# Conditioned three-layer transformer: rotation, attention and MLP, routed experts last

A Trainium2 kernel in Tile, and a series of changes to it. Each change is traced through the code, then its result is given.

The kernel keeps the four samples of x in SBUF, forms one 64-by-64 matrix exponential per sample (a series of order 10, then 16 squarings), and adds the rotated projection to x. A loop of NB = 12 trips, one per layer and sample, runs attention in `attend`. Between attention steps it draws work from generators in `fill`: projection, normalisation, and the routing of layer 2. The last block gathers routed tokens and expert weights by indirect DMA, runs TILES tiles of 256 tokens, and adds the results to the output rows. PSUM is shared by the tags "mm" (three slots), "big" (two slots of two banks) and "acc" (one slot), and dependencies are tracked per tile in the order in which the code issues the accesses.

## The inputs

The reference program's inputs, by name, type and shape:

~~~text
x: float32 [4, 512, 288]
cond_1152: float32 [4, 288]
L0_cond_P: float32 [288, 64]
L0_cond_W: float32 [2016, 288]
L0_cond_b: float32 [2016]
L1_cond_W_qkv: float32 [288, 864]
L1_cond_b_qkv: float32 [864]
L1_cond_W_proj: float32 [288, 288]
L1_cond_b_proj: float32 [288]
L1_cond_W_fc1: float32 [288, 1152]
L1_cond_b_fc1: float32 [1152]
L1_cond_W_fc2: float32 [1152, 288]
L1_cond_b_fc2: float32 [288]
L1_cond_W_ada: float32 [288, 1728]
L1_cond_b_ada: float32 [1728]
L2_cond_w_qkv: float32 [288, 864]
L2_cond_b_qkv: float32 [864]
L2_cond_w_proj: float32 [288, 288]
L2_cond_b_proj: float32 [288]
L2_cond_qn_g: float32 [18]
L2_cond_qn_b: float32 [18]
L2_cond_kn_g: float32 [18]
L2_cond_kn_b: float32 [18]
L2_cond_w1: float32 [288, 1152]
L2_cond_b1: float32 [1152]
L2_cond_w2: float32 [1152, 288]
L2_cond_b2: float32 [288]
L2_cond_w_ada: float32 [288, 1728]
L2_cond_b_ada: float32 [1728]
L3_cond_w_adaln: float32 [288, 1728]
L3_cond_b_adaln: float32 [1728]
L3_cond_w_qkv: float32 [288, 864]
L3_cond_b_qkv: float32 [864]
L3_cond_w_proj: float32 [288, 288]
L3_cond_b_proj: float32 [288]
L3_cond_w_gate: float32 [288, 4]
L3_cond_w1: float32 [4, 288, 1152]
L3_cond_b1: float32 [4, 1152]
L3_cond_w2: float32 [4, 1152, 288]
L3_cond_b2: float32 [4, 288]
~~~

## The kernel

This version passes the check below. Parts that the changes do not touch are left out, as marked.

~~~python
import itertools
from contextlib import ExitStack
import concourse.bass as bass
import concourse.tile as tile
from concourse import mybir
from concourse._compat import with_exitstack
from concourse.masks import make_identity
F32 = mybir.dt.float32
U32 = mybir.dt.uint32
AF = mybir.ActivationFunctionType
ALU = mybir.AluOpType
AX = mybir.AxisListType
PSUM = bass.MemoryType.PSUM
B, T, C = 4, 512, 288
NT = 4
KC, KP = 3, 96
KW, TAIL, STRIPS = 2, 32, 3
H, HD, HS = 16, 18, 32
VS = HD + 1
NG = 4
HP = 7
QP = HP * HD
QK = 2 * C
NQ = -(-QK // QP)
NO = -(-C // QP)
LO = C - (NO - 1) * QP
FF = 1152
NF = FF // 128
NE = 4
D = 64
NSK = D * (D - 1) // 2
SQUARINGS = 16
ORDER = 10
SCALE = HD ** -0.5
TS = 256
TILES = (2 * B * T + NE * (TS - 1)) // TS
EARLY = 5
HI = B * T // 128
XW = KW * 128 + STRIPS * TAIL
DIAG = 1e-30
@with_exitstack
def cond_seq_kernel(ctx: ExitStack, tc: tile.TileContext, a: dict, out: bass.AP):
# ... lines 43 to 45 left out
        def __init__(self, engine):
            self.engine = engine
        def __getattr__(self, name):
            f = getattr(self.engine, name)
            def call(*args, **kw):
                ins = f(*args, **kw)
                return tc.keep_in_program_order(ins) if pinned[0] else ins
            return call
# ... lines 54 to 57 left out
    const = ctx.enter_context(tc.tile_pool(name="const", bufs=1))
    wattn = ctx.enter_context(tc.tile_pool(name="wattn", bufs=2))
    wmlp = ctx.enter_context(tc.tile_pool(name="wmlp", bufs=1))
    work = ctx.enter_context(tc.tile_pool(name="work", bufs=2))
    mods = ctx.enter_context(tc.tile_pool(name="mods", bufs=1))
    ps = ctx.enter_context(tc.tile_pool(name="ps", bufs=2, space=PSUM))
    blocks = ctx.enter_context(ExitStack())
    fixed = blocks.enter_context(tc.tile_pool(name="fixed", bufs=1))
    def pmm(name):
        return ps.tile([128, 512], F32, tag="mm", name=name, bufs=3)
    def pbig(name):
        return ps.tile([128, 2, 512], F32, tag="big", name=name)
    def pacc(name):
        return ps.tile([128, 512], F32, tag="acc", name=name, bufs=1)
    def row(v):
        return v.rearrange("(o n) -> o n", o=1)
    hT = [const.tile([128, KW + 1, T], F32, name=f"hT{i}") for i in range(2)]
# ... lines 75 to 79 left out
    for b in range(B):
        xb = const.tile([128, NT, C], F32, name=f"x{b}")
        nc.scalar.dma_start(xb, a["x"][b].rearrange("(p j) c -> p j c", j=NT))
        x.append(xb)
    ident = const.tile([128, 128], F32, name="ident")
    make_identity(nc, ident)
    ones = const.tile([1, 128], F32, name="ones")
    nc.gpsimd.memset(ones, 1.0)
    eps6 = const.tile([128, 1], F32, name="eps6")
    nc.gpsimd.memset(eps6, 1e-6)
    eps5 = const.tile([128, 1], F32, name="eps5")
    nc.gpsimd.memset(eps5, 1e-5)
    varsel = const.tile([QP, HP, HD], F32, name="varsel")
# ... lines 93 to 98 left out
    scol = const.tile([QP, NQ], F32, name="scol")
# ... lines 100 to 102 left out
    def two_rows(t, c0, c1, w):
        return bass.AP(tensor=t.tensor, offset=t.offset + c0, ap=[[c1 - c0, 2], [t.ap[0][0], t.shape[0]], [1, w]])
    def kk(k):
        return KP + 1 if k == KC - 1 else KP
    def strip(i):
        return slice(i * TAIL, (i + 1) * TAIL)
    WA, WM = [], []
    def load(t, src):
        tc.keep_in_program_order(dma(t, src))
    def load_features(t, src):
        load(t[:, 0:KW, :], src[0:KW * 128].rearrange("(k p) n -> p k n", p=128))
        for i in range(STRIPS):
            load(t[strip(i), KW, :], src[KW * 128:])
    def load_attn(l, w_qkv, b_qkv, w_proj, b_proj):
        w_qkv, b_qkv, w_proj, b_proj = a[w_qkv], a[b_qkv], a[w_proj], a[b_proj]
        wqk = wattn.tile([128, KW + 1, QK], F32, tag="wqk", name=f"wqk{l}")
        load_features(wqk, w_qkv[:, 0:QK])
        wv = wattn.tile([128, KW + 1, C], F32, tag="wv", name=f"wv{l}")
        load_features(wv, w_qkv[:, QK:])
        brow = wattn.tile([1, QK], F32, tag="brow", name=f"brow{l}", bufs=1)
        load(brow, row(b_qkv[0:QK]))
        wp = wattn.tile([QP, NO, C], F32, tag="wp", name=f"wp{l}")
        nc.gpsimd.memset(wp[0:64, NO - 1, :], 0.0)
        bv = wattn.tile([QP, NO, 64], F32, tag="bv", name=f"bv{l}", bufs=1)
# ... lines 127 to 132 left out
    def to_columns(name, r):
# ... lines 134 to 137 left out
        t = const.tile([QP, NQ], F32, name=name)
# ... lines 139 to 142 left out
    def center_heads(l):
        wqk, brow = WA[l][0], WA[l][3]
        parts = wqk[:, 0:KW, :], wqk[0:STRIPS * TAIL, KW:, :]
        for i, t in enumerate([w.rearrange("p k (h d) -> p (k h) d", d=HD) for w in parts]
                              + [brow.rearrange("p (h d) -> p h d", d=HD)]):
            m = wattn.tile([t.shape[0], t.shape[1], 1], F32, tag=f"wmean{i}", name=f"wmean{i}", bufs=1)
            nc.vector.tensor_reduce(m, t, AX.X, ALU.add)
            nc.gpsimd.tensor_scalar_mul(m, m, -1.0 / HD)
            nc.gpsimd.tensor_add(t, t, m.to_broadcast(list(t.shape)))
    def projection_bias(l):
        wqk, wv, wp, brow, bv = WA[l]
        p = pmm(f"p_bv{l}")
        for m in range(NO):
            r = slice(0, QP if m < NO - 1 else LO)
            matmul(p[0:64, :C], bv[r, m, :], wp[r, m, :], start=(m == 0), stop=(m == NO - 1))
        vector.tensor_add(wp[0:64, NO - 1, :], wp[0:64, NO - 1, :], p[0:64, :C])
    def head_biases(l):
        QB[l] = to_columns(f"qkb{l}", WA[l][3])
        if l != 1:
            vector.tensor_mul(QB[l], QB[l], scol)
    QB = {}
    def load_mlp(l, w1, b1, w2, pool=None):
        w1, b1, w2 = (a[v] if isinstance(v, str) else v for v in (w1, b1, w2))
        pool = pool or wmlp
        t1 = pool.tile([128, KW + 1, FF], F32, tag="w1", name=f"w1_{l}")
        load_features(t1, w1)
        t4 = pool.tile([128, NF], F32, tag="b1", name=f"b1_{l}")
        load(t4, b1.rearrange("(f p) -> p f", p=128))
        t2 = pool.tile([128, NF, C], F32, tag="w2", name=f"w2_{l}")
        load(t2, w2.rearrange("(f p) n -> p f n", p=128))
        return t1, t2, t4
    EW = (KW + 1) * FF + NF * C + NF + C
    vw, mw = VS * H + HS - VS, 4 * HS
    store = [fixed.tile([128, max(EW, 2 * NG * T + NT * (vw + i * 2 * mw))], F32, name=f"store{i}") for i in range(2)]
    Q = [t[:, 0:NG * T].rearrange("p (g t) -> p g t", t=T) for t in store]
    K = [t[:, NG * T:2 * NG * T].rearrange("p (g t) -> p g t", t=T) for t in store]
    VW = [t[:, 2 * NG * T:2 * NG * T + NT * vw].rearrange("p (j n) -> p j n", n=vw) for t in store]
    V = [t[:, :, 0:VS * H].rearrange("p j (h r) -> p j h r", r=VS) for t in VW]
    ms = 2 * NG * T + NT * vw
    M = [store[1][:, ms + i * NT * mw:ms + (i + 1) * NT * mw].rearrange("p (j h r) -> p j h r", h=4, r=HS) for i in range(2)]
    rb = fixed.tile([QP, NO, T], F32, name="rb")
    oc = fixed.tile([QP, NO, T], F32, name="oc")
    rows = ctx.enter_context(tc.tile_pool(name="rows", bufs=1, space=bass.MemoryType.DRAM))
    zero_row = rows.tile([4, NG * T], F32, name="zero_row")
    one_row = rows.tile([4, NG * T], F32, name="one_row")
    etab = rows.tile([NE * 128, EW], F32, name="etab")
    xtab = rows.tile([B * T, XW + C], F32, name="xtab")
    mrow = rows.tile([3, B, C], F32, name="mrow")
# ... lines 191 to 210 left out
    scT = const.tile([KP + 1, KC, B], F32, name="scT")
# ... lines 212 to 217 left out
    gtab = rows.tile([6 * B, C], F32, name="gtab")
    btab = rows.tile([2, B, C], F32, name="btab")
    md = mods.tile([128, C], F32, name="md")
# ... lines 221 to 229 left out
    def borrow(i, name, p, n):
        shape, tag = (([128, KW + 1, FF], "w1"), ([128, NF, C], "w2"))[i]
        t = wmlp.tile(shape, F32, tag=tag, name=name)
        return t.rearrange("p k n -> p (k n)")[0:p, 0:n]
    def modulations(ns):
        for n in ns:
            l, half = divmod(n, 2)
            if half == 0:
                mt = mts[l] = const.tile([128, 4, KW + 1, B], F32, name=f"modT{l}")
                nc.gpsimd.memset(mt, 0.0)
            gr = mods.tile([B, C], F32, tag="gr", name=f"gr{n}")
            p = pmm(f"p_mod{n}")
            for k in range(KC):
                for s in range(3):
                    matmul(p[s * 32:s * 32 + B, :C], scT[0:kk(k), k, :],
                           was[n][0:kk(k), k, s * C:(s + 1) * C], start=(k == 0), stop=(k == KC - 1))
                yield 0.5
            for s in range(2):
                q = (2 * half + s) * 32
                scalar.copy(md[q:q + B], p[s * 32:s * 32 + B, :C])
            scalar.copy(gr, p[64:64 + B, :C])
            dma(gtab[n * B:(n + 1) * B], gr)
            if half and l < 2:
                br = mods.tile([B, C], F32, tag="br", name=f"br{l}")
                load(br, row(a[("L1_cond_b_fc2", "L2_cond_b2")[l]]).to_broadcast([B, C]))
                nc.gpsimd.tensor_mul(br, br, gr)
                dma(btab[l], br)
            if n == 5:
                sr = mods.tile([B, C], F32, tag="br", name="sr")
                scalar.activation(sr, p[32:32 + B, :C], AF.Copy, bias=1.0)
                dma(mrow.rearrange("s b c -> (s b) c")[0:B], md[64:64 + B])
                dma(mrow.rearrange("s b c -> (s b) c")[B:2 * B], sr)
                dma(mrow.rearrange("s b c -> (s b) c")[2 * B:], gr)
            if n + 2 < 6:
                load_ada(n + 2)
            if half:
                pt = pmm(f"p_modT{l}")
                for k in range(KW + 1):
                    w = 128 if k < KW else TAIL
                    transpose(pt[:w, k * 128:(k + 1) * 128], md[:, k * 128:k * 128 + w], ident)
                    for i in range(1 if k < KW else STRIPS):
                        scalar.copy(mts[l][i * TAIL:i * TAIL + w, :, k, :],
                                    pt[:w, k * 128:(k + 1) * 128].rearrange("p (s r) -> p s r", r=32)[:, :, :B])
                for s in (1, 3):
                    nc.gpsimd.tensor_scalar_add(mts[l][:, s], mts[l][:, s], 1.0)
                modT.append(mts[l])
                yield 0.6
    mts = {}
    def preload():
        tc.keep_in_program_order(nc.scalar.preload_act_table_set("natural_log_exp_and_others"))
    def to_featT(dst, b, src, scale, bias, strips):
        for k in range(KW + 1):
            p = pmm(f"p_t{b}_{k}")
# ... lines 283 to 289 left out
    with tc.tile_pool(name="l0", bufs=1) as l0, tc.tile_pool(name="l0w", bufs=2) as l0w, \
            tc.tile_pool(name="scratch", bufs=1, space=bass.MemoryType.DRAM) as scratch:
        zP = hT[1][:, 0:2, :]
        MT = hT[1][0:D, KW, 0:B * D]
        At = mods.tile([D, C], F32, name="At")
        X = l0.tile([D, 2 * D], F32, name="X")
        Wt = l0.tile([D, D], F32, name="Wt")
# ... lines 297 to 306 left out
        two = l0.tile([128, 128], F32, name="two")
        nc.gpsimd.tensor_scalar_mul(two, ident, 2.0)
        minus = l0.tile([D, D], F32, name="minus")
# ... lines 310 to 312 left out
        Fm = l0.tile([D, D], F32, name="Fm")
        Nm = l0.tile([D, D], F32, name="Nm")
        Rh = l0.tile([D, D], F32, name="Rh")
        Hs = l0.tile([D, D], F32, name="Hs")
        def to_all(name, i, src):
            p = pbig(name)[:D, 0, :src.shape[-1]]
            matmul(p, ident[:D, i:i + 1].to_broadcast([D, D]), src, start=True, stop=True)
            return p
        def gram_step(i):
            bc = to_all(f"g_bc{i}", i, X[:, i:i + D + 1])
            rn = l0w.tile([D, 1], F32, tag="rn", name=f"rn{i}")
# ... lines 324 to 329 left out
        def sign_step(i, bc):
# ... lines 331 to 334 left out
            st = l0w.tile([D, 4], F32, tag="st", name=f"st{i}")
# ... lines 336 to 341 left out
        def skew_and_exp():
            WT = [borrow(0, "WT0", KP, NSK + 1), borrow(1, "WT1", KP, NSK + 1),
                  l0.tile([KP + 1, NSK + 1], F32, name="WT2")]
# ... lines 345 to 349 left out
            for g in range(4):
                wr = l0w.tile([126, 4, C], F32, tag="wr", name=f"wr{g}")
# ... lines 352 to 372 left out
            vs = l0.tile([128, 504], F32, name="vs")
            vd = scratch.tile([B, NSK + 8], F32, name="vd")
            for q in range(4):
                r = slice(q * 32, q * 32 + B)
                scalar.copy(vs[r, :], pv[r, :504])
                load(vd[:, 1 + q * 504:1 + (q + 1) * 504], vs[r, :])
            up = l0.tile([D, B, D], F32, name="up")
            nc.gpsimd.memset(up, 0.0)
            for i in range(0, D, 2):
                c0, c1 = (r * (D - 1) - r * (r - 1) // 2 - r for r in (i, i + 1))
                j0 = 1 if i == 0 else 0
                w = D - j0
                load(up[i:i + 2, :, j0:], two_rows(vd, c0 + j0, c1 + j0, w))
            for n in range(2):
                load_ada(n)
            nc.gpsimd.affine_select(out=up, in_=up, compare_op=ALU.is_gt, fill=0.0, base=0,
                                    pattern=[[0, B], [1, D]], channel_multiplier=-1)
            yield
            while column[0] < 30:
                yield
                yield
            pt = pmm("p_up")
            for b in range(B):
                matmul(pt[:D, b * D:(b + 1) * D], up[:, b, :], ident[:D, :D], start=True, stop=True)
            yield
            S = l0.tile([128, 4, D], F32, name="S")
            Sf = S.rearrange("i m j -> i (m j)")
            for h in range(2):
                r = slice(h * D, (h + 1) * D)
                vector.tensor_sub(S[r, 0:2, :], up.rearrange("i (n h) j -> i h n j", h=2)[:, h],
                                  pt[:D, :B * D].rearrange("i (n h j) -> i h n j", h=2, j=D)[:, h])
            vector.tensor_scalar_mul(Sf[:, 2 * D:], Sf[:, :2 * D], -(0.5 ** SQUARINGS))
            vector.tensor_scalar_mul(Sf[:, :2 * D], Sf[:, :2 * D], 0.5 ** SQUARINGS)
            yield
            def products(name, left, right, twice=False):
                p = pacc(name)
                halves = [slice(h * D, (h + 1) * D) for h in range(2)]
                if twice:
                    for r in halves:
                        matmul(p[r, :4 * D], two[r, r], right[r].rearrange("i m j -> i (m j)"), start=True, stop=False)
                for m in range(4):
                    for r in halves:
                        matmul(p[r, m * D:(m + 1) * D], left[r, (m + 2) % 4, :], right[r, m, :],
                               start=not twice, stop=not twice or m == 3)
                return p[:, :4 * D]
            E = S
            for n in range(ORDER, 1, -1):
                p = products(f"p_ser{n}", S, E)
                E = l0w.tile([128, 4, D], F32, tag="E", name=f"ser{n}")
                yield
                vector.scalar_tensor_tensor(E.rearrange("i m j -> i (m j)"), p, 1.0 / n, Sf, ALU.mult, ALU.add)
                yield
            for n in range(SQUARINGS):
                p = products(f"p_sq{n}", E, E, twice=True)
                E2 = l0w.tile([128, 4, D], F32, tag="E", name=f"sq{n}")
                yield
                scalar.copy(E2.rearrange("i m j -> i (m j)"), p)
                yield
                E = E2
            Eb = l0.tile([D, B, D], F32, name="Eb")
            for b in range(B):
                scalar.copy(Eb[:, b, :], E[(b % 2) * D:(b % 2 + 1) * D, 2 + b // 2, :])
            Rm.append(Eb)
            yield
        def project_P():
            for n in range(2):
                xT = []
                for b in (2 * n, 2 * n + 1):
                    t = wattn.tile([128, KW + 1, QK], F32, tag="wqk", name=f"xT{b}")
# ... lines 442 to 460 left out
        def first_modulations():
            while column[0] < 41:
                yield
            for _ in modulations(range(2)):
                yield
                yield
# ... lines 467 to 470 left out
        for i in range(D):
# ... lines 472 to 474 left out
            if i == D - 1:
                dg = l0.tile([D, 3], F32, name="dg")
                junk = l0.tile([D, D], F32, name="junk")
# ... lines 478 to 497 left out
        Y = l0.tile([D, D], F32, name="Y")
# ... lines 499 to 502 left out
        RY = l0.tile([D, B * D], F32, name="RY")
# ... lines 504 to 508 left out
    def rotate(n):
        e = work.tile([128, C], F32, tag="gate", name=f"EU{n}")
        p = pmm(f"p_EU{n}")
        for h in range(2):
            m = slice((2 * n + h) * D, (2 * n + h + 1) * D)
            matmul(p[h * D:(h + 1) * D, :C], MT[:, m], At, start=True, stop=True)
        scalar.copy(e, p[:, :C])
        yield 0.6
        for h in range(2):
            r = slice(h * D, (h + 1) * D)
            for i in range(0, NT, 2):
                p = pbig(f"p_xr{2 * n + h}_{i}")
                for j in (i, i + 1):
                    matmul(p[:, j - i, :C], zP[r, n, j * 128:(j + 1) * 128], e[r], start=True, stop=True)
                    if n == 0 and h == 0:
                        xb = x[0][:, j, :]
                        vector.tensor_add(xb, p[:, j - i, :C], xb)
                        yield 0.3
                if n or h:
                    xb = x[2 * n + h][:, i:i + 2, :]
                    vector.tensor_add(xb, p[:, :, :C], xb)
                    yield 0.6
    NB, LOOK = 3 * B, 10
    def normalize(l, part, b, after=None):
        xn = []
        mv = work.tile([128, NT, 2], F32, tag="mv", name=f"mv{l}_{part}_{b}")
        for j in range(NT):
            while after is not None and (after, j) not in done:
                yield False
            s6 = work.tile([128, 6], F32, tag="s6", name=f"s6_{l}_{part}_{b}_{j}", bufs=4)
            vector.bn_stats(s6, x[b][:, j, :])
            vector.bn_aggr(mv[:, j, :], s6)
            yield True
        r = work.tile([128, 2, NT], F32, tag="rstd", name=f"rstd{l}_{part}_{b}")
        y, t, var = r[:, 0, :], r[:, 1, :], mv[:, :, 1]
        scalar.activation(y, var, AF.Ln, bias=eps6)
        scalar.activation(y, y, AF.Exp, scale=-0.5)
        yield True
        vector.scalar_tensor_tensor(t, var, 1e-6, y, ALU.add, ALU.mult)
        vector.tensor_mul(t, t, y)
        vector.tensor_scalar(t, t, -0.5, 1.5, ALU.mult, ALU.add)
        vector.tensor_mul(y, y, t)
        yield True
        for j in range(NT):
            t = work.tile([128, C], F32, tag="xn", name=f"xn{l}_{part}_{b}_{j}", bufs=8)
            vector.tensor_scalar(t, x[b][:, j, :], mv[:, j, 0:1], y[:, j:j + 1], ALU.subtract, ALU.mult)
            xn.append(t)
            yield True
        XN[l, part, b] = xn
    XN, done = {}, set()
    def layernorm(l, part, b, dst, norm):
        for _ in norm:
            pass
        for _ in to_featT(dst, b, XN.pop((l, part, b)), modT[l][:, 2 * part + 1], modT[l][:, 2 * part], 2 + part):
            yield 0.6
    def load_gates(n):
        l, b = divmod(n, B)
        GT[n] = []
        for part in range(2 if l < 2 else 1):
            t = work.tile([128, C], F32, tag="gate", name=f"gate{l}_{part}_{b}")
            r = (2 * l + part) * B + b
            load(t, gtab[r:r + 1].to_broadcast([128, C]))
            GT[n].append(t)
        if l < 2:
            t = work.tile([128, C], F32, tag="gb", name=f"gb{l}_{b}", bufs=1)
            load(t, btab[l, b:b + 1].to_broadcast([128, C]))
            GT[n].append(t)
    GT = {}
    def add_gated(l, part, b, j, src, g):
        t = work.tile([128, C], F32, tag="gated", name=f"gated{l}_{part}_{b}_{j}", bufs=3)
        vector.tensor_mul(t, src, g)
        nc.gpsimd.tensor_add(x[b][:, j, :], x[b][:, j, :], t)
    def hidden(pool, tag, bufs, l, b, h, w1, b1, func, between=lambda: None):
        gs = []
        for f0 in range(0, NF, 3):
            p = pbig(f"p_h{l}_{b}_{f0}")
            p = [p[:, 0, :], p[:, 1, :], pmm(f"p_h{l}_{b}_{f0 + 2}")]
            cols = [slice((f0 + i) * 128, (f0 + i + 1) * 128) for i in range(3)]
            for i in range(3):
                for k in range(KW):
                    matmul(p[i], w1[:, k, cols[i]], h[:, k, :], start=(k == 0), stop=False)
            for i in range(3):
                matmul(p[i], w1[strip(i), KW, cols[i]], h[strip(i), KW, :], start=False, stop=True)
            for i in range(3):
                f = f0 + i
                if f % 2 == 0:
                    t = pool.tile([128, 2, T], F32, tag=tag, name=f"hid{l}_{b}_{f}", bufs=bufs)
                scalar.activation(t[:, f % 2, :], p[i], func, bias=b1[:, f:f + 1])
                gs.append(t[:, f % 2, :])
            if f0 == 0:
                between()
        return gs
    def mlp_out(l, b, j, gs, w2):
        p = pmm(f"p_y{l}_{b}_{j}")
        for f in range(NF):
            matmul(p[:, :C], gs[f][:, j * 128:(j + 1) * 128], w2[:, f, :], start=(f == 0), stop=(f == NF - 1))
        return p[:, :C]
    def gather(t, tab, i):
        tc.keep_in_program_order(nc.gpsimd.indirect_dma_start(t, None, tab, bass.IndirectOffsetOnAxis(ap=i, axis=0)))
    def gather_weights(t):
        gather(store[t % 2][:, 0:EW], etab, widx[:, t:t + 1])
    def expert_tile(w):
        t1, t2, t3, t4 = 0, (KW + 1) * FF, (KW + 1) * FF + NF * C, (KW + 1) * FF + NF * C + NF
        return (w[:, t1:t2].rearrange("p (k n) -> p k n", n=FF), w[:, t2:t3].rearrange("p (f c) -> p f c", c=C),
                w[:, t3:t4], w[:, t4:t4 + C])
    def fill_table(part):
        e, part = divmod(part, 2)
        t1, t2, t3, t4 = expert_tile(etab[e * 128:(e + 1) * 128])
        w1 = a["L3_cond_w1"][e]
        if part == 0:
            for k in range(KW):
                load(t1[:, k], w1[k * 128:(k + 1) * 128])
            for i in range(128 // TAIL):
                load(t1[strip(i), KW], w1[KW * 128:])
        else:
            load(t2, a["L3_cond_w2"][e].rearrange("(f p) c -> p f c", p=128))
            load(t3, a["L3_cond_b1"][e].rearrange("(f p) -> p f", p=128))
            load(t4, row(a["L3_cond_b2"][e]).to_broadcast([128, C]))
    def wide(t, shape):
        return t.to_broadcast(shape)
    R = {}
    def prepare_routes():
        arena, at = borrow(0, "arena", 128, (KW + 1) * FF), [0]
        def tl(name, *dims):
            n = 1
            for d in dims:
                n *= d
            t = arena[:, at[0]:at[0] + n]
            at[0] += n
            names = [f"d{i}" for i in range(len(dims))]
            if len(dims) > 1:
                t = t.rearrange(f"p ({' '.join(names)}) -> p {' '.join(names)}", **{k: d for k, d in zip(names[1:], dims[1:])})
            R[name] = t
            return t
        def iota(t, base, pattern, mult):
            nc.gpsimd.iota(t, pattern=pattern, base=base, channel_multiplier=mult, allow_small_or_imprecise_dtypes=True)
# ... lines 645 to 673 left out
        vector.tensor_reduce(fl[:, 1:2], ge[:, 1::2], AX.X, ALU.add)
        high, isw, isid, last, isid3, room = (tl(n, 1) for n in ("high", "isw", "isid", "last", "isid3", "room"))
        vector.scalar_tensor_tensor(high, fl[:, 0:1], -16.0, part, ALU.mult, ALU.add)
        vector.scalar_tensor_tensor(isw, fl[:, 1:2], -2.0, fl[:, 0:1], ALU.mult, ALU.add)
        vector.tensor_scalar(isid, isw, -1.0, 1.0, ALU.mult, ALU.add)
        vector.tensor_scalar(last, fl[:, 1:2], NE - 1.0, None, ALU.is_equal)
        vector.tensor_mul(isid3, isid, last)
        vector.scalar_tensor_tensor(room, last, -1000.0, high, ALU.mult, ALU.add)
        tl("full", NE)
        nc.gpsimd.memset(tl("count", B * NT + 1, NE)[:, 0:1], 0.0)
        tl("table", 128)
        for name, dims in (("mods", (2, 2, C)), ("gt", (NT, NE, NE)), ("gte", (NT, NE, NE)), ("lg", (NT, NE)),
                           ("rank", (NT, NE)), ("m", (NT, NE)), ("mx", (NT, 1)), ("pos", (NT * NE,)),
                           ("above", (NT * NE, HI + 1)), ("lo", (NT * NE,)), ("hw", (NT * NE, 2, HI))):
            tl(name, *dims)
        for b in range(B):
            load(xtab[b * T:(b + 1) * T, XW:], mrow[2, b:b + 1].to_broadcast([T, C]))
    def load_mods(b):
        for i in range(2):
            load(R["mods"][:, b % 2, i], mrow[i, b:b + 1].to_broadcast([128, C]))
    def route(b):
        l, n16, h = 2, NT * NE, hT[1]
        held = pacc if b >= 2 else pmm
        xn = XN.pop((l, 1, b))
        shift, scale = R["mods"][:, b % 2, 0], R["mods"][:, b % 2, 1]
        for j in range(NT):
            vector.tensor_mul(xn[j], xn[j], scale)
            (nc.gpsimd if b < B - 1 else vector).tensor_add(xn[j], xn[j], shift)
            rows_j = xtab[b * T:(b + 1) * T].rearrange("(p j) c -> p j c", j=NT)[:, j]
            dma(rows_j[:, 0:C], xn[j])
            dma(rows_j[:, C:XW].rearrange("p (i t) -> p i t", t=TAIL),
                wide(xn[j][:, C - TAIL:].rearrange("p (o t) -> p o t", o=1), [128, STRIPS - 1, TAIL]))
            yield 0.6 if j < NT - 1 else 1.2
        for k in range(KW + 1):
            p = pmm(f"p_r{b}_{k}")
            w = 128 if k < KW else TAIL
            for j in range(NT):
# ... lines 711 to 785 left out
    def place(late):
# ... lines 787 to 789 left out
        small = work.tile([128, C], F32, tag="xn", name=f"places{late}", bufs=8)
# ... lines 791 to 832 left out
        sel = work.tile([128, C], F32, tag="xn", name=f"sel{late}", bufs=8)[:, 0:3 * ns].rearrange("p (s n) -> p s n", n=ns)
# ... lines 834 to 855 left out
    idx = const.tile([128, 2 * TILES], U32, name="idx")
    wt = const.tile([128, 2 * TILES], F32, name="wt")
    widx = const.tile([128, TILES], U32, name="widx")
    scratch = ctx.enter_context(tc.tile_pool(name="sums", bufs=2, space=bass.MemoryType.DRAM))
    with tc.tile_pool(name="attn", bufs=2) as at:
        gains = []
        def head_norms():
            for n, name in enumerate(("n_g", "n_b")):
                r = at.tile([1, 2, HD], F32, tag="r18", name=f"r{name}")
# ... lines 865 to 867 left out
                t = at.tile([128, 2, T], F32, tag="e", name=f"rr{name}", bufs=6)[0:1].rearrange("p s n -> p (s n)")[:, 0:QK]
# ... lines 869 to 872 left out
        def project(n, norm):
# ... lines 874 to 877 left out
            qd = scratch.tile([2 * H, HD, T], F32, tag="qd", name=f"qd{n}")
            flat = qd.rearrange("h d t -> (h d) t")
            def qk_job(m):
# ... lines 881 to 883 left out
                def evict():
                    bias = QB[l][0:w, m:m + 1]
                    t = at.tile([QP, T], F32, tag="stage", name=f"stage{n}_{m}", bufs=3)[0:w]
                    if l != 1:
                        scalar.activation(t, p[0:w], AF.Identity, bias=bias, scale=scol[0:w, m:m + 1])
                    else:
                        tmp = at.tile([128, 2, T], F32, tag="e", name=f"tmp{n}_{m}", bufs=6)
                        sq, rs = tmp[0:w, 0, :], tmp[0:w, 1, :]
                        scalar.activation(sq, p[0:w], AF.Square, bias=bias)
                        vector.tensor_scalar(t, p[0:w], bias, None, ALU.add)
                        yield 0.0
                        pv = pmm(f"p_var{n}_{m}")
                        matmul(pv[0:w], varsel.rearrange("p h d -> p (h d)")[0:w, 0:w], sq, start=True, stop=True)
                        scalar.activation(rs, pv[0:w], AF.Ln, bias=eps5[0:w])
                        scalar.activation(rs, rs, AF.Exp, scale=-0.5)
                        yield 0.86
                        vector.scalar_tensor_tensor(t, t, gains[0][0:w, m:m + 1], rs, ALU.mult, ALU.mult)
                        nc.gpsimd.tensor_scalar(t, t, gains[1][0:w, m:m + 1], None, ALU.add)
                    dma(flat[cols], t)
                return p[0:w], 0.86, lambda k, r: (wqk[r, k, cols], h[r, k, :]), evict
            def v_job(j):
                p = pmm(f"p_v{n}_{j}")
                def evict():
                    (scalar.copy if j % 2 else vector.tensor_copy)(
                        V[n % 2][:, j, :, 0:HD], p[:, :C].rearrange("p (h d) -> p h d", d=HD))
                    yield from ()
                return p[:, :C], 0.49, lambda k, r: (h[r, k, j * 128:(j + 1) * 128], wv[r, k, :]), evict
            jobs = [(qk_job, m) for m in range(NQ)] + [(v_job, j) for j in range(NT)]
            later = []
            for i in range(0, len(jobs), 2):
                pair = []
                for job, arg in jobs[i:i + 2]:
                    p, cost, operands, evict = job(arg)
                    for k in range(KW):
                        matmul(p, *operands(k, slice(0, 128)), start=(k == 0), stop=False)
                        yield cost
                    pair.append((p, operands, evict))
                for e in later:
                    yield from e
                for q, (p, operands, evict) in enumerate(pair):
                    matmul(p, *operands(KW, strip(q)), start=False, stop=True)
                later = [e for e in [evict() for p, operands, evict in pair] if next(e, None) is not None]
                yield 0.95
                if i <= NQ - 1 < i + 2:
                    for e in later:
                        yield from e
                    later = []
                    src = qd.rearrange("(s g i) d t -> s i d g t", s=2, i=4)
                    for s, t in enumerate((Q[n % 2], K[n % 2])):
                        for q in range(4):
# ... lines 934 to 938 left out
        def maxima(G, step):
            n, g = divmod(G, NG)
            j, hp = divmod(step, 2)
            p = pbig(f"p_s{G}_{step}")
            for i in range(2):
                r = slice((2 * hp + i) * HS, (2 * hp + i + 1) * HS)
# ... lines 945 to 952 left out
        def weigh(G, step):
# ... lines 954 to 959 left out
            e = at.tile([128, 2, T], F32, tag="e", name=f"e{G}_{step}", bufs=6)
# ... lines 961 to 968 left out
        def invert(n):
            sd, od = S.pop(n)
            r = fixed.tile([128, 64], F32, tag="sums", name=f"sums{n}")
# ... lines 972 to 977 left out
            rd = scratch.tile([H, T], F32, tag="rd", name=f"rd{n}")
            dma(rd.rearrange("h (q c) -> (h q) c", c=64), r)
            rd2 = scratch.tile([H, HD, T], F32, tag="rd2", name=f"rd2{n}")
# ... lines 981 to 1013 left out
        def attend(n, fill, total, norms):
            left = 0.0
            for step in range(8 * NG):
                g, s = divmod(step, 8)
                G = NG * n + g
                ahead, mstep = divmod(8 * G + s + LOOK, 8)
                if ahead < NG * NB:
                    while ahead // NG not in there:
                        next(fill)
                    maxima(ahead, mstep)
                E.append(weigh(G, s))
                if s == 8 - 2 and G + 1 < NG * NB:
                    take_maxima(G + 1)
                if s % 2 == 0:
                    give_values()
                left += total / (8 * NG) + (0.5 if s % 2 else -0.5)
                next(norms, None)
                while left > 0:
                    cost = next(fill, "end")
                    if cost == "end":
                        break
                    left -= cost or 0.0
                if s % 2:
                    ready.append((G, s // 2))
            for _ in fill:
                pass
            for _ in norms:
                pass
        def give_values():
# ... lines 1043 to 1049 left out
            if c == NT - 1:
                t = at.tile([128, T], F32, tag="o", name=f"o{G}", bufs=3)
                scalar.copy(t, PO[0])
                n, g = divmod(G, NG)
                if g == 0:
                    S[n] = (scratch.tile([H, T], F32, tag="sd", name=f"sd{n}"),
                            scratch.tile([H, HD, T], F32, tag="od", name=f"od{n}"))
# ... lines 1057 to 1059 left out
        def at_steps(gen, order):
            for c in order:
                if c == "I":
                    next(gen, None)
                yield c == "I"
        def first_ready(gens):
            while gens:
                for g in list(gens):
                    did = next(g, None)
                    if did:
                        break
                    if did is None:
                        gens.remove(g)
                yield
        def until_none(gen):
            for cost in gen:
                if cost is None:
                    return
                yield cost
        def routed(norm, b):
            for _ in norm:
                pass
            yield from route(b)
        E, ready, PO, S, there, norms = [], [], [None], {}, set(), {}
        turn = rotate(0)
        norm = normalize(0, 0, 0)
        next(turn)
        for _ in range(NT):
            next(turn)
            next(norm)
        for _ in norm:
            pass
        head_biases(0)
        for _ in turn:
            pass
        norm1 = normalize(0, 0, 1)
        rest = rotate(1)
        sent = False
        for cost in project(0, norm):
            next(norm1, None)
            sent = sent or cost is None
            if sent and cost == 0.95:
                next(rest, None)
        for _ in norm1:
            pass
# ... lines 1105 to 1115 left out
        for n in range(NB):
# ... lines 1117 to 1130 left out
            if n:
                load_gates(n - 1)
                inverse = invert(n - 1)
                side.append(at_steps(inverse, "..I..I.....III"))
                fill.append(finish(n - 1, inverse))
                total += 6.4
            if n + 1 < NB:
                fill.append(new)
                total += 5.7
            if n and last[0] < 2:
                norm2 = normalize(last[0], 1, last[1], n - 1)
                side.append(norm2)
                fill.append(layernorm(last[0], 1, last[1], hT[1], norm2))
                total += 1.8
            if n == NB - 3:
                prepare_routes()
                load_mods(0)
                load_mods(1)
            for r in {NB - 2: (0, 1), NB - 1: (2,)}.get(n, ()):
                norms[r] = normalize(2, 1, r, 2 * B + r)
                side.append(norms[r])
            if n == NB - 2:
                fill.append(routed(norms[0], 0))
                total += 18.0
            if n == NB - 1:
                fill = [routed(norms[1], 1), place(0), fill[0]]
                load_mods(2)
                total += 26.0
            if n == 0:
                fill.append(modulations(range(2, 6)))
                total += 7.2
            if n + 2 < NB:
                norm = normalize((n + 2) // B, 0, (n + 2) % B)
                side.append(norm)
            if 2 <= n < 2 + 2 * NE:
                fill_table(n - 2)
            attend(n, itertools.chain(*fill), total, first_ready(side))
            if n == 2 or n == B + 2:
                projection_bias(l + 1)
                head_biases(l + 1)
                if l == 0:
# ... lines 1172 to 1178 left out
        give_values()
        load_gates(NB - 1)
        last_inverse = invert(NB - 1)
        next(last_inverse)
        last_finish = finish(NB - 1, last_inverse)
    with tc.tile_pool(name="moe", bufs=1) as pool, tc.tile_pool(name="moe2", bufs=2) as pool2:
        out_rows = out.rearrange("b t c -> (b t) c")
        def slot(gen):
            for cost in gen:
                if cost >= 1.0:
                    return True
        def rest():
            norm = normalize(2, 1, B - 1, NB - 1)
            third = route(B - 2)
            for c in "BBIBBBIBBB":
                if c == "I":
                    next(last_inverse, None)
                else:
                    slot(third)
                    yield
            for _ in third:
                pass
            while slot(last_finish):
                next(norm, None)
                yield
            for _ in norm:
                pass
            yield
            for gen in (route(B - 1), place(1)):
                while slot(gen):
                    yield
        XG, HT = {}, {}
        def gather_tokens(t, hs=range(2)):
            for h in hs:
                g = XG[t, h] = pool2.tile([128, XW + C], F32, tag="xg", name=f"xg{t}_{h}", bufs=5)
                gather(g, xtab if t >= EARLY else xtab[0:2 * T], idx[:, 2 * t + h:2 * t + h + 1])
        def tokens_T(t):
            h = HT[t] = pool2.tile([128, KW + 1, TS], F32, tag="hTe", name=f"hTe{t}")
            p, q = pmm(f"p_te{t}"), pmm(f"p_tf{t}")
            for i in range(2):
                cols = slice(i * 128, (i + 1) * 128)
                for k in range(KW):
                    transpose(p[:, k * TS + i * 128:k * TS + (i + 1) * 128], XG[t, i][:, k * 128:(k + 1) * 128], ident)
                transpose(q[:XW - KW * 128, cols], XG[t, i][:, KW * 128:XW], ident)
            vector.tensor_copy(h[:, 0:KW].rearrange("p k n -> p (k n)"), p)
            scalar.copy(h[:XW - KW * 128, KW], q[:XW - KW * 128, :TS])
        def tile_pieces(t):
            w1, w2, b1, b2 = expert_tile(store[t % 2])
            h = HT.pop(t)
            g = pool2.tile([128, NF, TS], F32, tag="hid", name=f"hide{t}")
            for f0 in range(0, NF, 3):
                p = pbig(f"p_he{t}_{f0}")
                p = [p[:, 0, :TS], p[:, 1, :TS], pmm(f"p_he{t}_{f0 + 2}")[:, :TS]]
                cols = [slice((f0 + i) * 128, (f0 + i + 1) * 128) for i in range(3)]
                for i in range(3):
                    for k in range(KW):
                        matmul(p[i], w1[:, k, cols[i]], h[:, k, :], start=(k == 0), stop=False)
                for i in range(3):
                    matmul(p[i], w1[strip(i), KW, cols[i]], h[strip(i), KW, :], start=False, stop=True)
                for i in range(3):
                    f = f0 + i
                    scalar.activation(g[:, f], p[i], AF.Gelu_apprx_tanh, bias=b1[:, f:f + 1])
                yield
            if t + 1 < TILES:
                tokens_T(t + 1)
                if t + 2 < TILES and t + 2 != EARLY:
                    gather_tokens(t + 2, [0])
                yield
            ys = []
            for i in range(2):
                p = pmm(f"p_ye{t}_{i}")
                for f in range(NF):
                    matmul(p[:, :C], g[:, f, i * 128:(i + 1) * 128], w2[:, f, :], start=(f == 0), stop=(f == NF - 1))
                y = work.tile([128, C], F32, tag="gated", name=f"ye{t}_{i}", bufs=3)
                n = 2 * t + i
                vector.tensor_add(y, p[:, :C], b2)
                vector.scalar_tensor_tensor(y, y, wt[:, n:n + 1], XG.pop((t, i))[:, XW:], ALU.mult, ALU.mult)
                ys.append((y, n))
                if t + 2 < TILES and t + 2 != EARLY and i == 0:
                    gather_tokens(t + 2, [1])
                if i:
                    if t + 2 < TILES:
                        if t + 2 == EARLY:
                            for _ in others:
                                pass
                            gather_tokens(t + 2)
                        gather_weights(t + 2)
                    for y, n in ys:
                        tc.keep_in_program_order(nc.gpsimd.indirect_dma_start(
                            out_rows if t >= EARLY else out_rows[0:2 * T],
                            bass.IndirectOffsetOnAxis(ap=idx[:, n:n + 1], axis=0), y, None, compute_op=ALU.add))
                yield
        load_mods(B - 1)
        others = rest()
        for h in range(2):
            XG[0, h] = first[h]
        gather_tokens(1)
        gather_weights(1)
        tokens_T(0)
        next(others)
        for t in range(TILES):
            for _ in tile_pieces(t):
                next(others, None)
_INS = ['x', 'cond_1152', 'L0_cond_P', 'L0_cond_W', 'L0_cond_b',
        'L1_cond_W_qkv', 'L1_cond_b_qkv', 'L1_cond_W_proj', 'L1_cond_b_proj', 'L1_cond_W_fc1', 'L1_cond_b_fc1',
# ... lines 1284 to 1289 left out
_OUTS = [((4, 512, 288), 'float32')]
def kernel(**inputs):
# ... lines 1292 to 1298 left out
    for name in _INS:
        v = _np.ascontiguousarray(inputs[name])
        arrays[f"in_{name}_dram"] = v
        args[name] = nc.dram_tensor(f"in_{name}_dram", v.shape, _mybir.dt.from_np(v.dtype), kind="ExternalInput").ap()
    outs = []
    for i, (shape, dtype) in enumerate(_OUTS):
        dt = _mybir.dt.from_np(_np.dtype(dtype))
        outs.append(nc.dram_tensor(f"out_{i}_dram", shape, dt, kind="ExternalOutput").ap())
# ... lines 1307 to 1311 left out
~~~

## The check

Each version is built for the chip and then run in the instruction-level simulator with its race detector on. The run must end, and the outputs must be finite and agree with the reference within bounds. A version can fail by a data race (a PSUM bank conflict among them), a semaphore race, a deadlock, NaN or inf, wrong values, a read of memory that it has not written, or a refusal by the build. The simulator fills memory that was never written with NaN and refuses most reads of bytes that still belong to an earlier tile. Tile gives a tile its slot at its first write; tiles of one tag take their slots in the order in which the code first writes them, while other ready work may be reordered; a deadlock over slots is found when the kernel is built.

## Change 1, to the kernel above

~~~diff
--- before.py
+++ after.py
@@ -682,7 +682,7 @@
         tl("full", NE)
         nc.gpsimd.memset(tl("count", B * NT + 1, NE)[:, 0:1], 0.0)
         tl("table", 128)
-        for name, dims in (("mods", (2, 2, C)), ("gt", (NT, NE, NE)), ("gte", (NT, NE, NE)), ("lg", (NT, NE)),
+        for name, dims in (("mods", (2, C)), ("gt", (NT, NE, NE)), ("gte", (NT, NE, NE)), ("lg", (NT, NE)),
                            ("rank", (NT, NE)), ("m", (NT, NE)), ("mx", (NT, 1)), ("pos", (NT * NE,)),
                            ("above", (NT * NE, HI + 1)), ("lo", (NT * NE,)), ("hw", (NT * NE, 2, HI))):
             tl(name, *dims)
@@ -690,12 +690,13 @@
             load(xtab[b * T:(b + 1) * T, XW:], mrow[2, b:b + 1].to_broadcast([T, C]))
     def load_mods(b):
         for i in range(2):
-            load(R["mods"][:, b % 2, i], mrow[i, b:b + 1].to_broadcast([128, C]))
+            load(R["mods"][:, i], mrow[i, b:b + 1].to_broadcast([128, C]))
+        nc.gpsimd.tensor_scalar_add(R["mods"][:, 1], R["mods"][:, 1], 1.0)
     def route(b):
         l, n16, h = 2, NT * NE, hT[1]
         held = pacc if b >= 2 else pmm
         xn = XN.pop((l, 1, b))
-        shift, scale = R["mods"][:, b % 2, 0], R["mods"][:, b % 2, 1]
+        shift, scale = R["mods"][:, 0], R["mods"][:, 1]
         for j in range(NT):
             vector.tensor_mul(xn[j], xn[j], scale)
             (nc.gpsimd if b < B - 1 else vector).tensor_add(xn[j], xn[j], shift)
~~~

The change shrinks R["mods"] from two alternating slots to one and makes load_mods add 1.0 to the scale row after loading it. Two things are to be checked: whether R["mods"] holds sample b's own shift and scale at the time route(b) reads it, and whether the scale row that modulations writes to mrow still lacks the 1.0 that load_mods adds.

`R["mods"]` now has one slot, and every `load_mods(b)` writes it. At n == NB - 3 the code calls `load_mods(0)` and then `load_mods(1)`. `route(0)` is queued at n == NB - 2, so the slot holds sample 1's rows when `vector.tensor_mul(xn[j], xn[j], scale)` reads it. `load_mods(2)` precedes the `attend` in which `route(1)` runs, and `load_mods(B - 1)` precedes `others = rest()`, which runs `route(2)`. Samples 0, 1 and 2 use the rows of samples 1, 2 and 3. Only `route(3)` finds its own.

The scale row is made by `scalar.activation(sr, p[32:32 + B, :C], AF.Copy, bias=1.0)`, and `sr` is stored to rows B to 2 * B of the flattened `mrow`, which is `mrow[1]`. That row already holds 1 + scale, so the added `tensor_scalar_add` turns it into 2 + scale for all four samples.

Both faults enter at the same multiply, first in `route(0)`, and the wrong shift enters at the add after it. The sum goes through `dma(rows_j[:, 0:C], xn[j])` into `xtab`, which the experts gather. Every value is finite, and the expert inputs are wrong.

Verdict: it gives wrong values.

Result: the version gave wrong values.

~~~text
output 0 (4, 512, 288): relative error 5.863e-02 (under 2e-2 is asked for); farthest at (2, 473, 62): 0.04478144645690918 for -3.2779860496520996
~~~

## Change 2, to the kernel above

~~~diff
--- before.py
+++ after.py
@@ -388,7 +388,7 @@
             nc.gpsimd.affine_select(out=up, in_=up, compare_op=ALU.is_gt, fill=0.0, base=0,
                                     pattern=[[0, B], [1, D]], channel_multiplier=-1)
             yield
-            while column[0] < 30:
+            while column[0] < 33:
                 yield
                 yield
             pt = pmm("p_up")
@@ -404,16 +404,13 @@
             vector.tensor_scalar_mul(Sf[:, 2 * D:], Sf[:, :2 * D], -(0.5 ** SQUARINGS))
             vector.tensor_scalar_mul(Sf[:, :2 * D], Sf[:, :2 * D], 0.5 ** SQUARINGS)
             yield
-            def products(name, left, right, twice=False):
+            def products(name, left, right):
                 p = pacc(name)
-                halves = [slice(h * D, (h + 1) * D) for h in range(2)]
-                if twice:
-                    for r in halves:
-                        matmul(p[r, :4 * D], two[r, r], right[r].rearrange("i m j -> i (m j)"), start=True, stop=False)
                 for m in range(4):
-                    for r in halves:
+                    for h in range(2):
+                        r = slice(h * D, (h + 1) * D)
                         matmul(p[r, m * D:(m + 1) * D], left[r, (m + 2) % 4, :], right[r, m, :],
-                               start=not twice, stop=not twice or m == 3)
+                                         start=True, stop=True)
                 return p[:, :4 * D]
             E = S
             for n in range(ORDER, 1, -1):
@@ -423,10 +420,11 @@
                 vector.scalar_tensor_tensor(E.rearrange("i m j -> i (m j)"), p, 1.0 / n, Sf, ALU.mult, ALU.add)
                 yield
             for n in range(SQUARINGS):
-                p = products(f"p_sq{n}", E, E, twice=True)
+                p = products(f"p_sq{n}", E, E)
                 E2 = l0w.tile([128, 4, D], F32, tag="E", name=f"sq{n}")
                 yield
-                scalar.copy(E2.rearrange("i m j -> i (m j)"), p)
+                vector.scalar_tensor_tensor(E2.rearrange("i m j -> i (m j)"), E.rearrange("i m j -> i (m j)"),
+                                            2.0, p, ALU.mult, ALU.add)
                 yield
                 E = E2
             Eb = l0.tile([D, B, D], F32, name="Eb")
~~~

The change takes the doubled term of each squaring off the matmuls, adds it on the vector engine while leaving PSUM, and starts the series at column 33. Two things are to be checked: whether each start=True matmul in products leaves the finished quarters of p intact, and whether E keeps its slot of tag "E" until the instruction that writes E2 has read it.

`pacc` gives one [128, 512] F32 tile, a single 2 KiB bank. `products` sends eight matmuls there: m = 0 to 3 for each 64-partition half, each with its own 64 columns and `start=True, stop=True`. The Trainium skill, page "PSUM — Partial Sum Buffer", states that such a start clears the written-bits of the bank in the quadrants touched and leaves the data. No later matmul adds to a finished quarter, so all four stand until `p[:, :4 * D]` is read.

Tag "E" has two slots in `l0w`. `E` holds one, and the new `scalar_tensor_tensor` both reads `E` and makes the first write of `E2` in the other. The matmuls on `E` come before it, since `p` is its input. The slot of `E` is wanted next by the following squaring, whose first write reads `E2` and so comes after. The sum 2E + p is what the `two` matmul used to form, and only `p` is a PSUM input.

The gate of 33 is reached, because `first_modulations` already waits on `column[0] < 41`. Each squaring still yields twice.

Verdict: it passes the check.

Result: the version passed the check.

## Change 3, to the kernel above

~~~diff
--- before.py
+++ after.py
@@ -580,15 +580,26 @@
         nc.gpsimd.tensor_add(x[b][:, j, :], x[b][:, j, :], t)
     def hidden(pool, tag, bufs, l, b, h, w1, b1, func, between=lambda: None):
         gs = []
+        def banks(f0):
+            p = pbig(f"p_h{l}_{b}_{f0}")
+            return [p[:, 0, :], p[:, 1, :], pmm(f"p_h{l}_{b}_{f0 + 2}")]
+        def cols(f):
+            return slice(f * 128, (f + 1) * 128)
+        def tails(p, f0, first):
+            for i in range(3):
+                matmul(p[i], w1[strip(i), KW, cols(f0 + i)], h[strip(i), KW, :], start=first, stop=not first)
         for f0 in range(0, NF, 3):
-            p = pbig(f"p_h{l}_{b}_{f0}")
-            p = [p[:, 0, :], p[:, 1, :], pmm(f"p_h{l}_{b}_{f0 + 2}")]
-            cols = [slice((f0 + i) * 128, (f0 + i + 1) * 128) for i in range(3)]
+            if f0 != 3:
+                p = banks(f0)
             for i in range(3):
                 for k in range(KW):
-                    matmul(p[i], w1[:, k, cols[i]], h[:, k, :], start=(k == 0), stop=False)
-            for i in range(3):
-                matmul(p[i], w1[strip(i), KW, cols[i]], h[strip(i), KW, :], start=False, stop=True)
+                    matmul(p[i], w1[:, k, cols(f0 + i)], h[:, k, :], start=(k == 0 and f0 != 3),
+                           stop=(k == KW - 1 and f0 == 3))
+            if f0 != 3:
+                tails(p, f0, False)
+            if f0 == 0:
+                ahead = banks(3)
+                tails(ahead, 3, True)
             for i in range(3):
                 f = f0 + i
                 if f % 2 == 0:
@@ -597,6 +608,7 @@
                 gs.append(t[:, f % 2, :])
             if f0 == 0:
                 between()
+                p = ahead
         return gs
     def mlp_out(l, b, j, gs, w2):
         p = pmm(f"p_y{l}_{b}_{j}")
@@ -1226,19 +1238,39 @@
             w1, w2, b1, b2 = expert_tile(store[t % 2])
             h = HT.pop(t)
             g = pool2.tile([128, NF, TS], F32, tag="hid", name=f"hide{t}")
-            for f0 in range(0, NF, 3):
-                p = pbig(f"p_he{t}_{f0}")
-                p = [p[:, 0, :TS], p[:, 1, :TS], pmm(f"p_he{t}_{f0 + 2}")[:, :TS]]
-                cols = [slice((f0 + i) * 128, (f0 + i + 1) * 128) for i in range(3)]
-                for i in range(3):
-                    for k in range(KW):
-                        matmul(p[i], w1[:, k, cols[i]], h[:, k, :], start=(k == 0), stop=False)
-                for i in range(3):
-                    matmul(p[i], w1[strip(i), KW, cols[i]], h[strip(i), KW, :], start=False, stop=True)
-                for i in range(3):
-                    f = f0 + i
-                    scalar.activation(g[:, f], p[i], AF.Gelu_apprx_tanh, bias=b1[:, f:f + 1])
-                yield
+            def dense(f, first, last):
+                for k in range(KW):
+                    matmul(p[f], w1[:, k, f * 128:(f + 1) * 128], h[:, k, :], start=(first and k == 0),
+                           stop=(last and k == KW - 1))
+            def tails(fs, first):
+                for f in fs:
+                    matmul(p[f], w1[strip(f % 3), KW, f * 128:(f + 1) * 128], h[strip(f % 3), KW, :],
+                           start=first, stop=3 <= f < 6)
+            def gelus(fs):
+                for f in fs:
+                    scalar.activation(g[:, f], p[f], AF.Gelu_apprx_tanh, bias=b1[:, f:f + 1])
+            p = {}
+            for f0 in (0, 6):
+                q = pbig(f"p_he{t}_{f0}")
+                if f0 == 0:
+                    for n in range(2):
+                        for f in (3 * n, 3 * n + 1):
+                            p[f] = q[:, f % 3, n * TS:(n + 1) * TS]
+                            dense(f, n == 0, False)
+                        yield
+                    q = pmm(f"p_he{t}_2")
+                    for f in (2, 5):
+                        p[f] = q[:, f // 3 * TS:(f // 3 + 1) * TS]
+                        dense(f, f == 2, False)
+                    tails(range(6), False)
+                else:
+                    p[6], p[7], p[8] = q[:, 0, :TS], q[:, 1, :TS], pmm(f"p_he{t}_8")[:, :TS]
+                    tails(range(6, NF), True)
+                    gelus(range(6))
+                    for f in range(6, NF):
+                        dense(f, False, True)
+                    gelus(range(6, NF))
+            yield
             if t + 1 < TILES:
                 tokens_T(t + 1)
                 if t + 2 < TILES and t + 2 != EARLY:
~~~

The change issues some tail matmuls ahead of their dense ones in hidden and tile_pieces, and packs two feature blocks into one bank in tile_pieces. Two things are to be checked: whether every PSUM column's first matmul overwrites and no later start clears an open sum, and whether the "big" and "mm" slots suffice for the banks written before earlier activations free theirs.

In `hidden` each `p[i]` is a whole 512-column bank. For f0 = 3 the tail carries `start=True` over all 512 columns, and the dense matmuls add with start False. The other groups start at k == 0.

In `tile_pieces` blocks 0 and 3, 1 and 4, 2 and 5 share a bank in halves of 256 columns. Of these six, only blocks 0, 1 and 2 start. The Trainium skill, page "PSUM — Partial Sum Buffer", states that a start clears the bits of the whole bank and that a matmul without it overwrites where the bit is clear. So the first matmul of blocks 3 to 5 overwrites and the second adds. The tails of 0 to 5 never start, and `stop=3 <= f < 6` closes each bank at its last matmul. Blocks 6 to 8 start with tails in banks of their own.

`hidden` has two "big" and two "mm" tiles live before its first activations; f0 = 6 allocates after them. `tile_pieces` likewise holds two of each when `tails(range(6, NF), True)` runs, with no yield between `p_he{t}_2` and `gelus(range(6))`. Two "big" and three "mm" slots cover that, and the tile that `route` holds there uses `pacc`.

Verdict: it passes the check.

Result: the version passed the check.

## Change 4, to the kernel above

~~~diff
--- before.py
+++ after.py
@@ -580,15 +580,26 @@
         nc.gpsimd.tensor_add(x[b][:, j, :], x[b][:, j, :], t)
     def hidden(pool, tag, bufs, l, b, h, w1, b1, func, between=lambda: None):
         gs = []
+        def banks(f0):
+            p = pbig(f"p_h{l}_{b}_{f0}")
+            return [p[:, 0, :], p[:, 1, :], pmm(f"p_h{l}_{b}_{f0 + 2}")]
+        def cols(f):
+            return slice(f * 128, (f + 1) * 128)
+        def tails(p, f0, first):
+            for i in range(3):
+                matmul(p[i], w1[strip(i), KW, cols(f0 + i)], h[strip(i), KW, :], start=first, stop=not first)
         for f0 in range(0, NF, 3):
-            p = pbig(f"p_h{l}_{b}_{f0}")
-            p = [p[:, 0, :], p[:, 1, :], pmm(f"p_h{l}_{b}_{f0 + 2}")]
-            cols = [slice((f0 + i) * 128, (f0 + i + 1) * 128) for i in range(3)]
+            if f0 != 3:
+                p = banks(f0)
             for i in range(3):
                 for k in range(KW):
-                    matmul(p[i], w1[:, k, cols[i]], h[:, k, :], start=(k == 0), stop=False)
-            for i in range(3):
-                matmul(p[i], w1[strip(i), KW, cols[i]], h[strip(i), KW, :], start=False, stop=True)
+                    matmul(p[i], w1[:, k, cols(f0 + i)], h[:, k, :], start=(k == 0 and f0 != 3),
+                           stop=(k == KW - 1 and f0 == 3))
+            if f0 != 3:
+                tails(p, f0, False)
+            if f0 == 0:
+                ahead = banks(3)
+                tails(ahead, 3, True)
             for i in range(3):
                 f = f0 + i
                 if f % 2 == 0:
@@ -597,6 +608,7 @@
                 gs.append(t[:, f % 2, :])
             if f0 == 0:
                 between()
+                p = ahead
         return gs
     def mlp_out(l, b, j, gs, w2):
         p = pmm(f"p_y{l}_{b}_{j}")
@@ -1198,6 +1210,7 @@
                     yield
             for _ in third:
                 pass
+            load_mods(B - 1)
             while slot(last_finish):
                 next(norm, None)
                 yield
@@ -1268,14 +1281,13 @@
                             out_rows if t >= EARLY else out_rows[0:2 * T],
                             bass.IndirectOffsetOnAxis(ap=idx[:, n:n + 1], axis=0), y, None, compute_op=ALU.add))
                 yield
-        load_mods(B - 1)
         others = rest()
         for h in range(2):
             XG[0, h] = first[h]
         gather_tokens(1)
         gather_weights(1)
+        next(others)
         tokens_T(0)
-        next(others)
         for t in range(TILES):
             for _ in tile_pieces(t):
                 next(others, None)
~~~

The change issues the second group's tail matmuls early in hidden, moves load_mods(B - 1) into rest, and runs next(others) before tokens_T(0). Two things are to be checked: whether R["mods"] slot 1 receives sample B - 1's rows after route(1) and before route(B - 1) reads them, and whether the sums opened in ahead survive until the dense matmuls add to them.

`R["mods"]` is indexed by b % 2, so sample 3 uses slot 1 and sample 2 uses slot 0. The earlier reader of slot 1, `route(1)`, is in the fill of n == NB - 1, which `attend` drains with `for _ in fill:`. In `rest`, `load_mods(B - 1)` stands after `for _ in third:`, and `(route(B - 1), place(1))` comes later in the same generator. The rows therefore arrive after `route(1)` and before `route(3)`. `third` is `route(2)` and reads slot 0, filled by `load_mods(2)`. The earlier `next(others)` stops at the 1.2 yield of `route(2)`. By then it has written `xtab` rows from 2 * T upward, while `gather_tokens(1)` reads `xtab[0:2 * T]`.

In `hidden`, `tails(ahead, 3, True)` opens three whole banks with `start=True` over 512 columns. Their slots stay taken until the activations of f = 3 to 5, so nothing in `between()` can be given those banks. The activations of f = 0 to 2 read other banks. The dense matmuls then carry start False, add to the tail sums, and stop at k == KW - 1. Two "big" slots and two of the three "mm" slots hold both groups, and f0 = 6 reuses the first "big" slot after its activations.

Verdict: it passes the check.

Result: the version passed the check.

## Change 5, on top of change 3

~~~diff
--- before.py
+++ after.py
@@ -930,16 +930,13 @@
                         matmul(p, *operands(k, slice(0, 128)), start=(k == 0), stop=False)
                         yield cost
                     pair.append((p, operands, evict))
-                for e in later:
-                    yield from e
                 for q, (p, operands, evict) in enumerate(pair):
                     matmul(p, *operands(KW, strip(q)), start=False, stop=True)
                 later = [e for e in [evict() for p, operands, evict in pair] if next(e, None) is not None]
                 yield 0.95
+                for e in later:
+                    yield from e
                 if i <= NQ - 1 < i + 2:
-                    for e in later:
-                        yield from e
-                    later = []
                     src = qd.rearrange("(s g i) d t -> s i d g t", s=2, i=4)
                     for s, t in enumerate((Q[n % 2], K[n % 2])):
                         for q in range(4):
@@ -1089,20 +1086,17 @@
                     return
                 yield cost
         def routed(norm, b):
+            load_mods(b)
             for _ in norm:
                 pass
             yield from route(b)
+        first = [hT[0].rearrange("p k t -> p (k t)")[:, h * (XW + C):(h + 1) * (XW + C)] for h in range(2)]
         E, ready, PO, S, there, norms = [], [], [None], {}, set(), {}
-        turn = rotate(0)
-        norm = normalize(0, 0, 0)
-        next(turn)
-        for _ in range(NT):
-            next(turn)
-            next(norm)
-        for _ in norm:
+        for _ in rotate(0):
             pass
         head_biases(0)
-        for _ in turn:
+        norm = normalize(0, 0, 0)
+        for _ in norm:
             pass
         norm1 = normalize(0, 0, 1)
         rest = rotate(1)
~~~

The change finishes each pair's evictions right after its own tail matmuls, adds load_mods(b) to routed, defines first, and runs rotate(0) wholly before normalize(0, 0, 0). Two things are to be checked: whether every evict has issued its store to qd before src is read, and whether load_mods(b) in routed writes its R["mods"] slot only when no other sample's rows there are needed.

NQ is 5 and NT is 4, so nine jobs run as pairs at i = 0, 2, 4, 6, 8, and `if i <= NQ - 1 < i + 2` holds at i = 4, the pair of `qk_job` 4 and `v_job` 0. For l != 1 the `evict` of a `qk_job` reaches no yield, so the `next` that builds `later` already runs it to `dma(flat[cols], t)`. For l == 1 it stops at 0.0 and stays in `later`. The moved loop `yield from e` then finishes it, store included, in its own pair and ahead of the `if`. All five stores are issued before `src` is read, and the tile `qd` orders those reads after them. Each pass assigns `later` anew, so no finished generator is needed again.

`routed` exists for b = 0 and 1 only, and its `load_mods(b)` runs at the first step. Sample 0 writes slot 0 in the fill of n = 10, which `attend` drains before `load_mods(2)` is called at n = 11. Sample 1 writes slot 1, and sample 3's rows go there only in the last block.

`rotate(0)` completes x[0] and x[1] before `normalize(0, 0, 0)` reads x[0]. `first` is only a view.

Verdict: it passes the check.

Result: the version passed the check.

## Change 6, on top of change 3

~~~diff
--- before.py
+++ after.py
@@ -1156,8 +1156,6 @@
                 total += 1.8
             if n == NB - 3:
                 prepare_routes()
-                load_mods(0)
-                load_mods(1)
             for r in {NB - 2: (0, 1), NB - 1: (2,)}.get(n, ()):
                 norms[r] = normalize(2, 1, r, 2 * B + r)
                 side.append(norms[r])
@@ -1165,18 +1163,23 @@
                 fill.append(routed(norms[0], 0))
                 total += 18.0
             if n == NB - 1:
-                fill = [routed(norms[1], 1), place(0), fill[0]]
-                load_mods(2)
-                total += 26.0
+                fill = [routed(norms[1], 1), fill[0], place(0)]
+                total += 22.0
             if n == 0:
                 fill.append(modulations(range(2, 6)))
                 total += 7.2
+                projection_bias(0)
             if n + 2 < NB:
                 norm = normalize((n + 2) // B, 0, (n + 2) % B)
                 side.append(norm)
             if 2 <= n < 2 + 2 * NE:
                 fill_table(n - 2)
             attend(n, itertools.chain(*fill), total, first_ready(side))
+            if n == NB - 1:
+                for h in range(2):
+                    gather(first[h], xtab[0:2 * T], idx[:, h:h + 1])
+                gather_weights(0)
+                load_mods(B - 2)
             if n == 2 or n == B + 2:
                 projection_bias(l + 1)
                 head_biases(l + 1)
~~~

The change drops the early load_mods calls, runs place(0) last in the final fill, adds projection_bias(0), and issues first gathers and load_mods(B - 2) after the last attend. Two things are to be checked: whether R["mods"] holds the rows of samples 0 and 1 when route(0) and route(1) read it, and whether layer 0's wp receives its bias exactly once, before its use.

For "mods", `tl(name, *dims)` names columns of `arena` and writes nothing. `arena` is the "w1" tile that `borrow` takes from the one slot that `wmlp` has for that tag, which held the weights of `load_mlp` before. Those columns are written by `load_mods`. The diff deletes `load_mods(0)` and `load_mods(1)` at n = NB - 3 = 9 and `load_mods(2)` at n = 11. What remains is `load_mods(B - 2)` after the `attend` of n = 11 and `load_mods(B - 1)` in the last block. `routed(norms[0], 0)` runs in the fill of n = 10, and the first instruction of `route(0)` is `vector.tensor_mul(xn[j], xn[j], scale)` with `R["mods"][:, 0, 1]`. Nothing has written those columns of `arena`, so their bytes still belong to layer 1's `w1`, and the read is refused.

`projection_bias(0)` adds into `wp[0:64, NO - 1, :]` at n = 0, before `finish(n - 1, inverse)` is first appended at n = 1. Whether the lines left out add that bias as well cannot change this result, since a second addition is no refused read and the run stops in `route(0)`, before any comparison. The reordered `place(0)` and the added gathers belong to n = 11, also after the fatal read.

Verdict: it reads memory that it has not written, or goes out of bounds.

Result: the version read memory that it had not written, or went out of bounds.

~~~text
RuntimeError: Attempt to read data for sbuf tensor arena_8964 (id: 981) accessed memory that's potentially conflicting with
  - w1_1_5910 (line 167, id: 649)
~~~
